# A change to a kernel

A Trainium2 kernel in Tile. Each change is traced through the code before it is run; then its result is given, and at the end why.

## The inputs

From the reference program:

~~~python
kernel_name = 'mk_cond_seq_d2_seqx_r2_c47fb6'
~~~

The reference program's inputs, by name, type and shape:

~~~text
x: float32 [32, 128, 512]
cond_1024: float32 [32, 512]
mask_BxS_bk0: bool [32, 128]
L0_cond_ada_w: float32 [512, 1536]
L0_cond_ada_b: float32 [1536]
L0_cond_ssm_w1: float32 [512, 512]
L0_cond_ssm_b1: float32 [512]
L0_cond_ssm_w2: float32 [512, 512]
L0_cond_ssm_b2: float32 [512]
L0_cond_bwd_w1: float32 [512, 512]
L0_cond_bwd_b1: float32 [512]
L0_cond_bwd_w2: float32 [512, 512]
L0_cond_bwd_b2: float32 [512]
L0_cond_ffada_w: float32 [512, 1536]
L0_cond_ffada_b: float32 [1536]
L0_cond_ff_w1: float32 [512, 1024]
L0_cond_ff_b1: float32 [1024]
L0_cond_ff_w2: float32 [1024, 512]
L0_cond_ff_b2: float32 [512]
L1_cond_ln1_w: float32 [512]
L1_cond_ln1_b: float32 [512]
L1_cond_ln2_w: float32 [512]
L1_cond_ln2_b: float32 [512]
L1_cond_wq: float32 [512, 512]
L1_cond_bq: float32 [512]
L1_cond_wk: float32 [512, 512]
L1_cond_bk: float32 [512]
L1_cond_wv: float32 [512, 512]
L1_cond_bv: float32 [512]
L1_cond_wo: float32 [512, 512]
L1_cond_bo: float32 [512]
L1_cond_wt_attn: float32 [512, 1024]
L1_cond_bt_attn: float32 [1024]
L1_cond_wt_ffn: float32 [512, 1024]
L1_cond_bt_ffn: float32 [1024]
L1_cond_w1: float32 [512, 2048]
L1_cond_b1: float32 [2048]
L1_cond_w2: float32 [2048, 512]
L1_cond_b2: float32 [512]
~~~

## The kernel

This version passes the check below. Parts that the changes do not touch are left out, as marked.

~~~python
import math
from contextlib import ExitStack
import concourse.bass as bass
import concourse.tile as tile
from concourse import mybir
from concourse.masks import make_identity
from concourse._compat import with_exitstack
F32 = mybir.dt.float32
FPR = mybir.dt.float32r
I32 = mybir.dt.int32
BF16 = mybir.dt.bfloat16
U8 = mybir.dt.uint8
U32 = mybir.dt.uint32
AF = mybir.ActivationFunctionType
ALU = mybir.AluOpType
AX = mybir.AxisListType
PSUM = bass.MemoryType.PSUM
DRAM = bass.MemoryType.DRAM
B, S, D = 32, 128, 512
NH, HD = 16, 32
EARLY = 6
LAG = 2
NOSLOT = 8192.0
@with_exitstack
def tile_kernel(ctx: ExitStack, tc: tile.TileContext, a: dict, out: bass.AP):
    nc = tc.nc
    P = 128
    cp = ctx.enter_context(tc.tile_pool(name="const", bufs=1))
    wp = ctx.enter_context(tc.tile_pool(name="w", bufs=40))
    rawp = ctx.enter_context(tc.tile_pool(name="raw", bufs=4))
    xp = ctx.enter_context(tc.tile_pool(name="x", bufs=8))
    sp = ctx.enter_context(tc.tile_pool(name="tmp", bufs=2))
    sm = ctx.enter_context(tc.tile_pool(name="small", bufs=3))
    dp = ctx.enter_context(tc.tile_pool(name="dram", bufs=1, space=DRAM))
    psy = ctx.enter_context(tc.tile_pool(name="psy", bufs=4, space=PSUM))
    psh = ctx.enter_context(tc.tile_pool(name="psh", bufs=2, space=PSUM))
    pst = ctx.enter_context(tc.tile_pool(name="pst", bufs=2, space=PSUM))
    uid = [0]
    mark = {}
    NOSYNC = mybir.DependencyInfo(mybir.DependencyClass.NoSync, mybir.DependencyReason.DATA)
    SYNC = mybir.DependencyInfo(mybir.DependencyClass.Sync, mybir.DependencyReason.DATA)
    def nm(s):
        uid[0] += 1
        return f"{s}_{uid[0]}"
    x_src = [a["x"][b] for b in range(B)]
    def load_x(src, b):
        t = xp.tile([P, D], F32, tag="x", name=nm("x"))
        nc.sync.dma_start(t, src[b])
        return t
    ident = cp.tile([P, P], F32, name="ident")
    make_identity(nc, ident)
    cond = sp.tile([P, D], F32, tag="xh", name="cond")
    nc.sync.dma_start(cond[:B, :], a["cond_1024"])
    abc = tc.alloc_tile_pool(name="abc", bufs=1, reuse_waits="tile")
    mrow = abc.tile([B, P // 4], I32, name="mrow")
    nc.scalar.dma_start(mrow, a["mask_BxS_bk0"])
    mrowf = abc.tile([B, P], F32, name="mrowf")
    nc.vector.tensor_copy(mrowf, mrow.bitcast(U8))
    ones = abc.tile([P, P], F32, name="ones")
    nc.vector.memset(ones, 1.0)
    upper = abc.tile([P, P], F32, name="upper")
    nc.gpsimd.affine_select(upper, ones, pattern=[[1, P]], compare_op=ALU.is_ge, fill=0.0, base=0,
                            channel_multiplier=-1)
    upper_s = abc.tile([B, B], F32, name="upper_s")
    nc.gpsimd.affine_select(upper_s, ones[:B, :B], pattern=[[1, B]], compare_op=ALU.is_ge, fill=0.0, base=-1,
                            channel_multiplier=-1)
    iota_i = sp.tile([P, 4, P], I32, tag="nf", name="iota_i", bufs=3)[:, 0, :]
    nc.gpsimd.iota(iota_i, pattern=[[1, P]], base=0, channel_multiplier=0)
    iota128 = abc.tile([P, P], F32, name="iota128")
    nc.vector.tensor_copy(iota128, iota_i)
    seg_i = abc.tile([P, 2, 4], I32, name="seg_i")
    nc.gpsimd.iota(seg_i, pattern=[[1, 2], [2, 4]], base=0, channel_multiplier=0)
    seg8 = abc.tile([P, 2, 4], F32, name="seg8")
    nc.vector.tensor_copy(seg8, seg_i)
    tok_i = abc.tile([P, 2, B], I32, name="tok_i")
    nc.gpsimd.iota(tok_i[:, 0, :], pattern=[[0, B]], base=0, channel_multiplier=1)
    nc.gpsimd.iota(tok_i[:, 1, :], pattern=[[1, B]], base=0, channel_multiplier=0)
    tok_sb = abc.tile([P, 2, B], BF16, name="tok_sb")
# ... lines 79 to 84 left out
    COL = {}
# ... lines 86 to 89 left out
    cols = cp.tile([P, nvec], F32, name="cols")
    def load_vecs():
        vrow = abc.tile([P, P], F32, name="vrow")
        for name, n in vec_rows:
            nc.sync.dma_start(vrow[COL[name] : COL[name] + n, :], a[name].rearrange("(n p) -> n p", p=P))
        pt = pst.tile([P, 4, P], F32, tag="t", name=nm("pt"))
        nc.tensor.transpose(pt[:, 0, :nvec], vrow[:nvec, :], ident[:nvec, :nvec])
        nc.vector.tensor_copy(cols, pt[:, 0, :nvec])
    last_row = [None]
    def row_bcast(pool, name, tag):
        t = pool.tile([P, D], F32, tag=tag, name=nm("row"), bufs=1)
        last_row[0] = nc.sync.dma_start(t, a[name].unsqueeze(0).to_broadcast([P, D]))
        return t
    mT = pst.tile([P, 4, P], F32, tag="t", name=nm("pt"))
    mTw = nc.tensor.transpose(mT[:, 0, :B], mrowf, ident[:B, :B])
    sil = sp.tile([P, D], F32, tag="xh", name="sil")
    nc.scalar.activation(sil[:B, :], cond[:B, :], AF.Silu)
    sT = cp.tile([P, 4, B], F32, name="sT")
    tT = cp.tile([P, 4, B], F32, name="tT")
    for src, dst in ((sil, sT), (cond, tT)):
        pt = pst.tile([P, 4, P], F32, tag="t", name=nm("pt"))
        for c in range(4):
            with tc.issue_after(mTw.ins):
                nc.tensor.transpose(pt[:, c, :B], src[:B, c * P : (c + 1) * P], ident[:B, :B])
        nc.vector.tensor_copy(dst, pt[:, :, :B])
    last_load = [None]
    def load_raw(src, kc, pool=None, tag="raw"):
        t = (pool or rawp).tile([P, D], F32, tag=tag, name=nm("raw"))
        last_load[0] = nc.sync.dma_start(t, src[kc * P : (kc + 1) * P, :])
        return t
    def ada_load(part, pool=None, tag="raw", wide=False):
        wn, _, _, cb = part
        src = a[wn][:, cb * D : (cb + 1) * D]
        if not wide:
            return [load_raw(src, kc, pool, tag) for kc in range(4)]
        t = pool.tile([P, 4, D], F32, tag=tag, name=nm("raw"))
        last_load[0] = nc.sync.dma_start(t, src.rearrange("(k p) n -> p k n", p=P))
        return [t[:, kc, :] for kc in range(4)]
    def ada_bias(parts):
        brow = sp.tile([P, D], F32, tag="xh", name=nm("brow"))
        for j, (wn, bn, lt, cb) in enumerate(parts):
            last_row[0] = nc.sync.dma_start(
                brow[32 * j : 32 * j + 32, :],
                a[bn][cb * D : (cb + 1) * D].unsqueeze(0).to_broadcast([32, D]),
            )
        return brow
    def ada_mm(parts, ws, steps=None, ps=None):
        if ps is None:
            ps = psy.tile([P, D], F32, tag="y", name=nm("ada"))
        for j, kc in steps or [(j, kc) for j in range(len(parts)) for kc in range(4)]:
            nc.tensor.matmul(
                ps[32 * j : 32 * j + 32, :], parts[j][2][:, kc, :], ws[j][kc],
                start=(kc == 0), stop=(kc == 3), tile_position=(0, 32 * j),
            )
        return ps
    def ada_emb(ps, brow, n, emb=None):
        if emb is None:
            emb = sp.tile([P, D], F32, tag="o", name=nm("emb"), bufs=3)
        nc.vector.tensor_tensor(emb[: 32 * n, :], ps[: 32 * n, :], brow[: 32 * n, :], ALU.add)
        return emb
    def ada_cols(emb, n):
        pt = pst.tile([P, 4, P], F32, tag="t", name=nm("pt"))
        for c in range(4):
            nc.tensor.transpose(
                pt[:, c, : 32 * n], emb[: 32 * n, c * P : (c + 1) * P], ident[: 32 * n, : 32 * n]
            )
        return pt
    def l0_cols(emb, key):
        pt = ada_cols(emb, 3)
        sc = cp.tile([P, 4, B], F32, name="sc" + key)
        sh = cp.tile([P, 4, B], F32, name="sh" + key)
        nc.vector.tensor_scalar_add(sc, pt[:, :, 0:32], 1.0)
        nc.vector.tensor_copy(sh, pt[:, :, 32:64])
        g = dp.tile([B, D], F32, name="gate" + key)
        nc.sync.dma_start(g, emb[64:96, :])
        return sc, sh, g
    L1_ADA = [
        ("L1_cond_wt_attn", "L1_cond_bt_attn", tT, 0), ("L1_cond_wt_attn", "L1_cond_bt_attn", tT, 1),
        ("L1_cond_wt_ffn", "L1_cond_bt_ffn", tT, 0), ("L1_cond_wt_ffn", "L1_cond_bt_ffn", tT, 1),
    ]
    def l1_cols(emb):
        pt = ada_cols(emb, 4)
        res = []
        for i, (wn, bn) in enumerate((("L1_cond_ln1_w", "L1_cond_ln1_b"), ("L1_cond_ln2_w", "L1_cond_ln2_b"))):
            sc1 = sm.tile([P, 4, B], F32, tag="sc1", name=nm("sc1"), bufs=2)
            nc.vector.tensor_scalar_add(sc1, pt[:, :, 64 * i + 32 : 64 * i + 64], 1.0)
            sc = cp.tile([P, 4, B], F32, name=f"scL{i}")
            sh = cp.tile([P, 4, B], F32, name=f"shL{i}")
            wcol = cols[:, COL[wn] : COL[wn] + 4].unsqueeze(2).to_broadcast([P, 4, B])
            bcol = cols[:, COL[bn] : COL[bn] + 4].unsqueeze(2).to_broadcast([P, 4, B])
            nc.vector.tensor_tensor(sc, sc1, wcol, ALU.mult)
            nc.vector.tensor_tensor(sc1, sc1, bcol, ALU.mult)
            nc.vector.tensor_tensor(sh, sc1, pt[:, :, 64 * i : 64 * i + 32], ALU.add)
            res.append((sc, sh))
        return res
    def prep(src, pool=None, tag="w", eng=None, after=None):
        pool = pool or wp
        res = []
        def gen():
            for kc in range(4):
                raw = load_raw(src, kc)
                if after is not None:
                    tc.add_manual_dep(last_load[0].ins, after.ins.name, SYNC, reason="after the gathers")
                hi = pool.tile([P, D], FPR, tag=tag, name=nm("whi"))
                lo = pool.tile([P, D], FPR, tag=tag, name=nm("wlo"))
                nc.scalar.copy(hi, raw)
                (eng or nc.vector).tensor_tensor(lo, raw, hi.bitcast(F32), ALU.subtract)
                res.append((hi, lo))
                yield
        return res, gen()
    def run(g):
        for _ in g:
            pass
    def stats_ops(xs, eps):
        n = len(xs)
        st = sm.tile([P, n, 6], F32, tag=f"st{n}", name=nm("st"))
        mv = sm.tile([P, n, 2], F32, tag=f"mv{n}", name=nm("mv"))
        v = sm.tile([P, n], F32, tag=f"v{n}", name=nm("v"))
        nmean = sm.tile([P, n], F32, tag=f"nm{n}", name=nm("nmean"))
        yi = sm.tile([P, n], I32, tag=f"yi{n}", name=nm("yi"))
        y = yi.bitcast(F32)
        w = sm.tile([P, n], F32, tag=f"nw{n}", name=nm("nw"))
        def ops():
            for i in range(n):
                yield nc.vector.bn_stats(st[:, i, :], xs[i])
                yield nc.vector.bn_aggr(mv[:, i, :], st[:, i, :])
            yield nc.vector.tensor_scalar_add(v, mv[:, :, 1], eps)
            yield nc.vector.tensor_scalar_mul(nmean, mv[:, :, 0], -1.0)
            yield nc.vector.tensor_scalar(yi, v.bitcast(I32), 1, None, ALU.logical_shift_right)
            yield nc.vector.tensor_scalar(yi, yi, -1, 0x5F3759DF, ALU.mult, ALU.add)
            for _ in range(3):
                yield nc.vector.tensor_tensor(w, y, y, ALU.mult)
                yield nc.vector.scalar_tensor_tensor(w, w, -0.5, v, ALU.mult, ALU.mult)
                yield nc.vector.scalar_tensor_tensor(y, w, 1.5, y, ALU.add, ALU.mult)
        return nmean, y, ops()
    def ln_stats(xs, eps):
        nmean, y, ops = stats_ops(xs, eps)
        run(ops)
        return nmean, y
    def in_order(*gens):
        prev = None
        for g, k in gens:
            for _ in range(k):
                i = next(g)
                if prev is not None:
                    tc.add_manual_dep(i.ins, prev.ins.name, NOSYNC, reason="an order that hides latencies")
                prev = i
    def ln(xs, b0, sc, sh, eps, nh, nl, eng=None):
        n = len(xs)
        nmean, y = ln_stats(xs, eps)
        yield
        for i in range(n):
            b = b0 + i
            xh = sp.tile([P, D], F32, tag="xh", name=nm("xh"))
            (eng or nc.gpsimd).tensor_scalar(xh, xs[i], nmean[:, i : i + 1], y[:, i : i + 1], ALU.add, ALU.mult)
            pt = pst.tile([P, 4, P], F32, tag="t", name=nm("pt"))
            for c in range(4):
                nc.tensor.transpose(pt[:, c, :], xh[:, c * P : (c + 1) * P], ident)
            nf = sp.tile([P, 4, P], F32, tag="nf", name=nm("nf"), bufs=3)
            for c in range(4):
                mark["nf"] = nc.scalar.activation(
                    nf[:, c, :], pt[:, c, :], AF.Identity, scale=sc[:, c, b : b + 1], bias=sh[:, c, b : b + 1]
                )
            tok = slice(i * P, (i + 1) * P)
            nc.vector.tensor_copy(nh[:, :, tok], nf)
            mark["nl"] = nc.vector.tensor_tensor(nl[:, :, tok], nf, nh[:, :, tok].bitcast(F32), ALU.subtract)
            yield
    def mlp_chunks(hp, TB, nh, nl, w1, gelu, bcol, parts=1):
        hs = {}
        def chunk(m, pool=psh, tag="h"):
            ph = pool.tile([P, TB], F32, tag=tag, name=nm("ph"))
            u, ms = w1(m // 4), slice((m % 4) * P, (m % 4) * P + P)
            np_ = 1 if m else parts
            for q in range(np_):
                tq = slice(q * TB // np_, (q + 1) * TB // np_)
                n = 0
                for kc in range(4):
                    whi, wlo = u[kc]
                    for l, rr in ((whi, nh), (whi, nl), (wlo, nh)):
                        nc.tensor.matmul(ph[:, tq], l[:, ms], rr[:, kc, tq], start=(n == 0), stop=(n == 11))
                        n += 1
            g = hp.tile([P, TB], F32, tag="g", name=nm("g"), bufs=2)
            mark["gelu"] = nc.scalar.activation(g, ph, gelu, bias=cols[:, bcol[m] : bcol[m] + 1])
            g2 = hp.tile([P, 2, TB], FPR, tag="g2", name=nm("g2"), bufs=4)
# ... lines 274 to 278 left out
    def mlp(TB, chunks, w2, nmc, hooks):
        nb = TB // P
        chunk, hs = chunks
        ys = [psy.tile([P, D], F32, tag="y", name=nm("y")) for _ in range(nb)]
# ... lines 283 to 301 left out
        return ys
    def store(dst, t):
        nc.sync.dma_start(dst, t)
    def colrange(name, n):
        return list(range(COL[name], COL[name] + n))
    abn = [
        tc.alloc_tile_pool(name="abn0", bufs=1, side="right", reuse_waits="tile"),
        tc.alloc_tile_pool(name="abn1", bufs=1, reuse_waits="tile"),
    ]
    abh = tc.alloc_tile_pool(name="abh", bufs=2, reuse_waits="tile")
    def new_n(pool, TB):
        return (
            pool.tile([P, 4, TB], FPR, tag="nh", name=nm("nh")),
            pool.tile([P, 4, TB], FPR, tag="nl", name=nm("nl")),
        )
    mcol = abc.tile([P, B], F32, name="mcol")
    nc.vector.tensor_copy(mcol, mT[:, 0, :B])
    rtot = sm.tile([B, 1], F32, tag="rtot", name="rtot", bufs=1)
    nc.vector.tensor_reduce(rtot, mrowf, AX.X, ALU.add)
    rtb = sp.tile([P, D], F32, tag="xh", name="rtb")[:B, :P]
    nc.vector.tensor_copy(rtb, rtot.to_broadcast([B, P]))
    pp = psh.tile([P, D], F32, tag="h", name=nm("pos"))
    nc.tensor.matmul(pp[:, :B], upper, mcol, start=True, stop=False)
    nc.tensor.matmul(pp[:, :B], rtb, upper_s, start=False, stop=True)
    pn = psh.tile([P, D], F32, tag="h", name=nm("cnt"))
    cntw = nc.tensor.matmul(pn[:, :1], rtb, ones[:B, :1], start=True, stop=True)
    cnt = abc.tile([P, 1], I32, name="cnt")
    nc.vector.tensor_copy(cnt, pn[:, :1])
    slot = abc.tile([P, B], F32, name="slot")
    nc.vector.scalar_tensor_tensor(slot, pp[:, :B], -1.0 - NOSLOT, mcol, ALU.add, ALU.mult)
    slot_i = abc.tile([P, B], I32, name="slot_i")
    nc.vector.tensor_scalar_add(slot_i, slot, NOSLOT)
    part_i = abc.tile([P, 2, B], I32, name="part_i")
    nc.vector.tensor_scalar(part_i[:, 0, :], slot_i, 63, None, ALU.bitwise_and)
    nc.vector.tensor_scalar(part_i[:, 1, :], slot_i, 6, None, ALU.logical_shift_right)
    part = abc.tile([P, 2, B], F32, name="part")
    nc.vector.tensor_copy(part, part_i)
    def token_list():
        rh = abc.tile([P, B, 2, 3, 4], BF16, tag="rh", name=nm("rh"), bufs=1)
        for h in range(2):
            rhw = nc.vector.tensor_tensor(
                rh[:, :, h, 2, :], part[:, 1, :].unsqueeze(2).to_broadcast([P, B, 4]),
                seg8[:, h, :].unsqueeze(1).to_broadcast([P, B, 4]), ALU.is_equal)
        for h in range(2):
            for k in range(2):
                nc.gpsimd.tensor_tensor(
                    rh[:, :, h, k, :], rh[:, :, h, 2, :], tok_sb[:, k, :].unsqueeze(2).to_broadcast([P, B, 4]), ALU.mult)
        pls = [psh.tile([P, D], F32, tag="h", name=nm("pl")) for _ in range(2)]
        for q in range(4):
            oh = sp.tile([P, 8, 64], BF16, tag=("nf", "o")[q // 3], name=nm("onehot"), bufs=3)
            with tc.issue_after(rhw.ins):
                nc.vector.tensor_tensor(
                    oh, iota128[:, :64].unsqueeze(1).to_broadcast([P, 8, 64]),
                    part[:, 0, 8 * q : 8 * q + 8].unsqueeze(2).to_broadcast([P, 8, 64]), ALU.is_equal)
            for k in range(8):
                b = 8 * q + k
                for h in range(2):
                    mark["pl"] = nc.tensor.matmul(
                        pls[h][64 * h : 64 * h + 64, :12], oh[:, k, :], rh[:, b, h, :, :],
                        start=(b == 0), stop=(b == B - 1), tile_position=(0, 64 * h))
        pl = sm.tile([P, 12], F32, tag="pl", name=nm("pl"), bufs=1)
        for h in range(2):
            nc.vector.tensor_copy(pl[64 * h : 64 * h + 64, :], pls[h][64 * h : 64 * h + 64, :12])
        idf = sm.tile([P, 4], F32, tag="idf", name=nm("idf"), bufs=2)
        nc.vector.scalar_tensor_tensor(idf, pl[:, 4:8], float(P), pl[:, 0:4], ALU.mult, ALU.add)
        ids = sm.tile([P, 4], I32, tag="ids", name=nm("ids"), bufs=2)
        nc.vector.tensor_copy(ids, idf)
        bidf = sm.tile([P, 4], F32, tag="bidf", name=nm("bidf"), bufs=2)
        nc.vector.tensor_copy(bidf, pl[:, 4:8])
        sf = sm.tile([P, 4], F32, tag="sf", name=nm("sf"), bufs=2)
        nc.vector.tensor_scalar(sf, pl[:, 8:12], -NOSLOT, NOSLOT, ALU.mult, ALU.add)
        nc.vector.tensor_tensor(sf, sf, idf, ALU.add)
        sids = sm.tile([P, 4], I32, tag="sids", name=nm("sids"), bufs=2)
        last = nc.vector.tensor_copy(sids, sf)
        bsel = sp.tile([P, D], F32, tag="xh", name=nm("bsel")).rearrange("p (i k) -> p i k", i=4)[:, :, :96]
        nc.vector.tensor_tensor(
            bsel.rearrange("p i (r b) -> p i r b", r=3),
            iota128[:, :B].unsqueeze(1).unsqueeze(1).to_broadcast([P, 4, 3, B]),
            bidf.unsqueeze(2).unsqueeze(2).to_broadcast([P, 4, 3, B]), ALU.is_equal)
        pt = pst.tile([P, 4, P], F32, tag="t", name=nm("pt"))
        for i in range(4):
            nc.tensor.transpose(pt[:96, i, :], bsel[:, i, :], ident)
        bT = abc.tile([96, 4, P], FPR, tag="bT", name=nm("bT"))
        bTw = nc.scalar.copy(bT, pt[:96])
        return ids.bitcast(U32), bT, sids.bitcast(U32), last, bTw
    L0_A, L0_FF = ([("L0_cond_" + w + "_w", "L0_cond_" + w + "_b", sT, j) for j in (1, 0, 2)] for w in ("ada", "ffada"))
    wsA = [ada_load(part, wp, "w") for part in L0_A]
    biasA = ada_bias(L0_A)
    with tc.issue_after(cntw.ins):
        psA = ada_mm(L0_A, wsA, [(0, 0), (0, 1)])
    embL = abc.tile([P, D], F32, name="embL")
    def after(load, ins):
        tc.add_manual_dep(load.ins, ins.ins.name, SYNC, reason="leave the DMA queues to the gathers")
    eh = abc.tile([96, D], FPR, name="eh")
    el = abc.tile([96, D], FPR, name="el")
    def gather(dst, src, idx, n):
        return nc.gpsimd.indirect_dma_start(
            out=dst, out_offset=None, in_=src, in_offset=bass.IndirectOffsetOnAxis(ap=idx, axis=0),
            bounds_check=n - 1, oob_is_err=False)
    x_flat = a["x"].rearrange("b s d -> (b s) d")
    x1 = dp.tile([B * S, D], F32, name="x1")
    def gather_x(ids):
        xs = []
        for i in range(4):
            t = xp.tile([P, D], F32, tag="x", name=nm("xg"))
            w = gather(t, x_flat, ids[:, i : i + 1], B * S)
            xs.append(t)
        return xs, w
    def emb_rows(dst, bT, i, k):
        r = slice(32 * k, 32 * k + 32)
        nc.tensor.matmul(dst, bT[r, i, :], eh[r, :], start=True, stop=False, tile_position=(32 * k, 0))
        nc.tensor.matmul(dst, bT[r, i, :], el[r, :], start=False, stop=True, tile_position=(32 * k, 0))
    def sel_norm(xs, bT, nh, nl):
        n = 4
        Es = [[], []]
        for k in range(2):
            for i in range(n):
                if k == 0:
                    E = psy.tile([P, D], F32, tag="y", name=nm("E"))
                elif i < 2:
                    E = pst.tile([P, 4, P], F32, tag="t", name=nm("E")).rearrange("p c t -> p (c t)")
                else:
                    E = psh.tile([P, D], F32, tag="h", name=nm("E"))
                emb_rows(E, bT, i, k)
                Es[k].append(E)
        (nmA, rsA, A), (nmB, rsB, Bg) = (stats_ops(xs[2 * h : 2 * h + 2], 1e-6) for h in range(2))
        nmean, rstd = ([(k[0], k[1])[i // 2][:, i % 2 : i % 2 + 1] for i in range(n)] for k in ((nmA, nmB), (rsA, rsB)))
        xhs = [sp.tile([P, D], F32, tag=("xh", "nf")[i // 2], name=nm("xh"), bufs=2 + i // 2) for i in range(n)]
        def normed():
            for i in range(n):
                yield nc.vector.scalar_tensor_tensor(xhs[i], xs[i], nmean[i], Es[0][i], ALU.add, ALU.mult)
                yield nc.vector.scalar_tensor_tensor(xhs[i], xhs[i], rstd[i], Es[1][i], ALU.mult, ALU.add)
        X = normed()
        in_order((A, 8), (Bg, 2), (A, 3), (Bg, 2), (A, 3), *((Bg, 1), (A, 1)) * 3, *((X, 1), (Bg, 2)) * 4, (Bg, 2), (X, 4))
        for i in range(n):
            xh = xhs[i]
            pt = pst.tile([P, 4, P], F32, tag="t", name=nm("pt"))
            for c in range(4):
                nc.tensor.transpose(pt[:, c, :], xh[:, c * P : (c + 1) * P], ident)
            tok = slice(i * P, (i + 1) * P)
            nc.scalar.copy(nh[:, :, tok], pt)
            last = nc.vector.tensor_tensor(nl[:, :, tok], pt, nh[:, :, tok].bitcast(F32), ALU.subtract)
        return last
    def sel_mlp(nh, nl, xs, bT, sids, hooks, opool, otag, obufs):
        Gs = []
        def gates():
            for i in range(4):
                G = abh.tile([P, D], F32, tag="G", name=nm("G"), bufs=4)
                pg = psh.tile([P, D], F32, tag="h", name=nm("pg"))
                emb_rows(pg, bT, i, 2)
                nc.scalar.copy(G, pg)
                Gs.append(G)
        def bias():
            for i in range(4):
                gr = opool.tile([P, D], F32, tag=otag, name=nm("gr"), bufs=obufs)
                nc.gpsimd.tensor_tensor(gr, Gs[i], rowA[0], ALU.mult)
                nc.gpsimd.tensor_tensor(xs[i], xs[i], gr, ALU.add)
        hooks.setdefault(1, []).append(gates)
        hooks.setdefault(4, []).append(bias)
        chunks = mlp_chunks(abh, 512, nh, nl, lambda u: wA[("ssm_w1", "bwd_w1")[u]], AF.Gelu,
                            colrange("L0_cond_ssm_b1", 4) + colrange("L0_cond_bwd_b1", 4))
        ys = mlp(512, chunks, lambda u: wA[("ssm_w2", "bwd_w2")[u]], 8, hooks)
        ws = []
        for i in range(4):
            nc.vector.tensor_tensor(ys[i], ys[i], Gs[i], ALU.mult)
            t = opool.tile([P, D], F32, tag=otag, name=nm("o"), bufs=obufs)
            nc.vector.tensor_tensor(t, ys[i], xs[i], ALU.add)
            w = nc.gpsimd.indirect_dma_start(
                out=x1[:, :], out_offset=bass.IndirectOffsetOnAxis(ap=sids[:, i : i + 1], axis=0), in_=t,
                in_offset=None, bounds_check=B * S - 1, oob_is_err=False)
            for w0 in ws:
                tc.declare_no_dep(w.ins, w0.ins, reason="the rows of different slots are different")
            ws.append(w)
        return ws
    ids0, bT0, sids0, sidw, bTw = token_list()
    with tc.issue_after(mark["pl"].ins):
        ada_mm(L0_A, wsA, [(0, 2), (0, 3)] + [(j, kc) for j in (1, 2) for kc in range(4)], psA)
    embA = ada_emb(psA, biasA, 3)
    nc.vector.tensor_scalar_add(embA[0:32, :], embA[0:32, :], 1.0)
    nc.scalar.copy(eh, embA[:96, :])
    nc.vector.tensor_tensor(el, embA[:96, :], eh.bitcast(F32), ALU.subtract)
    xs0, xg0 = gather_x(ids0)
    nA = new_n(abn[0], 512)
    def table(func, after):
        t = sm.tile([P, 4], F32, tag="warm", name=nm("warm"), bufs=1)
        with tc.issue_after(after.ins):
            return nc.scalar.activation(t, ident[:, :4], func)
    table(AF.Gelu, bTw)
    nl0 = sel_norm(xs0, bT0, *nA)
    wA = {}
    def prepA(k):
        wA[k], g = prep(a["L0_cond_" + k], eng=nc.gpsimd if k != "bwd_w1" else None,
                        after=xg0)
        with tc.issue_after(xg0.ins), tc.issue_after(nl0.ins):
            run(g)
    prepA("ssm_w1")
    prepA("ssm_w2")
    load_vecs()
    wsB = []
    for part_, tag in zip(L0_FF, ("nh", "nl")):
        with tc.issue_after(last_load[0].ins):
            wsB.append(ada_load(part_, abn[1], tag, wide=True))
            after(last_load[0], xg0)
    with tc.issue_after(last_load[0].ins):
        wsB.append(ada_load(L0_FF[2], xp, "x"))
        biasB = ada_bias(L0_FF)
    adas = {"B": l0_cols(ada_emb(ada_mm(L0_FF, wsB), biasB, 3), "B")}
    def copy_x(m):
        with tc.issue_after((last_row if m == 0 else last_load)[0].ins):
            for k in (range(4) if m == 0 else range(3 * m + 1, 3 * m + 4)):
                nc.sync.dma_start(x1[k * 256 : (k + 1) * 256, :], x_flat[k * 256 : (k + 1) * 256, :])
    x2 = [dp.tile([P, D], F32, name=f"x2_{b}") for b in range(B)]
    x3 = [dp.tile([P, D], F32, name=f"x3_{b}") for b in range(B)]
    def unitsB():
        return [a["L0_cond_ff_w1"][:, 0:512], a["L0_cond_ff_w2"][0:512, :],
                a["L0_cond_ff_w1"][:, 512:1024], a["L0_cond_ff_w2"][512:1024, :]]
    def unitsC():
        return [a["L1_cond_" + k] for k in ("wq", "wk", "wv", "wo")]
    def unitsD():
        r = []
        for u in range(4):
            r.append(a["L1_cond_w1"][:, u * 512 : (u + 1) * 512])
            r.append(a["L1_cond_w2"][u * 512 : (u + 1) * 512, :])
        return r
    wB, wC, wD = [], [], []
    uB, uC, uD = unitsB(), unitsC(), unitsD()
    def prep_into(lst, src, pool=None, tag="w", eng=None):
        def f():
            res, g = prep(src, pool, tag, eng)
            lst.append(res)
            run(g)
        return f
    def rows():
        r = row_bcast(abh, "L0_cond_ssm_b2", "rowA")
        after(last_row[0], xg0)
        r2 = row_bcast(abh, "L0_cond_bwd_b2", "rowB")
        after(last_row[0], xg0)
        with tc.issue_after(nl0.ins):
            nc.vector.tensor_tensor(r, r, r2, ALU.add)
        rowA.append(r)
    rowA = []
    hooks = {m: [lambda m=m: copy_x(m)] for m in range(1, 5)}
    copy_x(0)
    def after_gelu(f):
        def g():
            with tc.issue_after(mark["gelu"].ins):
                f()
        return g
    hooks[0] = [after_gelu(lambda: prepA("bwd_w1"))]
    hooks[1] += [after_gelu(lambda: prepA("bwd_w2")), rows]
    hooks[3].append(prep_into(wB, uB[0]))
    wsL, biasL = [], []
    def loadL():
        with tc.issue_after(last_load[0].ins):
            wsL.append(ada_load(L1_ADA[0], abn[1], "nh", wide=True))
            wsL.append(ada_load(L1_ADA[1], abn[1], "nl", wide=True))
            wsL.append(ada_load(L1_ADA[2], xp, "x"))
            wsL.append(ada_load(L1_ADA[3]))
            biasL.append(ada_bias(L1_ADA))
    hooks[4].append(loadL)
    scat = sel_mlp(*nA, xs0, bT0, sids0, hooks, sp, "o", 3)
    with tc.issue_after(mark["mm"].ins):
        ada_emb(ada_mm(L1_ADA, wsL), biasL[0], 4, embL)
    n_sel = nc.values_load(cnt[0:1, 0:1], min_val=0, max_val=B * S,
                           skip_runtime_bounds_check_because="a count of 4096 mask entries")
    with tc.For_i(512, n_sel, 512) :
        nc.vector.tensor_scalar_add(seg8, seg8, 8.0)
        idsL, bTL, sidsL, _, _ = token_list()
        xsL, _ = gather_x(idsL)
        nL = new_n(abn[0], 512)
        sel_norm(xsL, bTL, *nL)
        for w in sel_mlp(*nL, xsL, bTL, sidsL, {}, abh, "g", 2):
            for w0 in scat:
                tc.declare_no_dep(w.ins, w0.ins, reason="the rows of different slots are different")
    x_last = [None]
    def load_x1(b):
        t = xp.tile([P, D], F32, tag="x", name=nm("x"))
        x_last[0] = ld = nc.sync.dma_start(t, x1[b * P : (b + 1) * P, :])
        for w in scat:
            tc.add_manual_dep(ld.ins, w.ins.name, SYNC, reason="the rows of the selected tokens")
        return t
    xc, nC = {}, {}
    def ln2(src, i, cp_, pool, sc, sh, store_n, store_x):
        if cp_ == 0:
            store_n[i] = new_n(pool, 256)
            store_x[i] = []
        b = 2 * i + cp_
        x_t = load_x(src, b)
        store_x[i].append(x_t)
        nh, nl = store_n[i]
        tok = slice(cp_ * P, cp_ * P + P)
        run(ln([x_t], b, sc, sh, 1e-5, nh[:, :, tok], nl[:, :, tok]))
    x_cur = [load_x1(i) for i in range(4)]
    n_cur = new_n(abn[0], 512)
    for b0, b1 in ((0, 1), (1, 4)):
        run(ln(x_cur[b0:b1], b0, adas["B"][0], adas["B"][1], 1e-6, *(n[:, :, b0 * P : b1 * P] for n in n_cur), eng=nc.vector))
    ln0_last = mark["nl"]
    with tc.issue_after(x_last[0].ins):
        prep_into(wB, uB[1], eng=nc.gpsimd)()
    table(AF.Gelu_apprx_tanh, mark["nf"])
    rowB = row_bcast(abh, "L0_cond_ff_b2", "rowB")
    with tc.issue_after(last_load[0].ins):
        x_next = [load_x1(4 + i) for i in range(4)]
    for i in range(8):
        hooks = {}
        def add(m, f):
            hooks.setdefault(m, []).append(f)
        if i == 0:
            for u in (2, 3):
                add(u - 2, after_gelu(prep_into(wB, uB[u], eng=nc.gpsimd)))
        if i == 1:
            add(1, lambda: adas.__setitem__("L1", l1_cols(embL)))
        if i == 3:
            add(2, prep_into(wC, uC[0]))
        if i == 7:
            abn[0].release()
            cn = tc.alloc_tile_pool(name="cn", bufs=2, side="right", reuse_waits="tile")
            for k in range(4):
                add(4 + k, lambda k=k: ln2(x2, k // 2, k % 2, cn, *adas["L1"][0], nC, xc))
            add(4, prep_into(wC, uC[1]))
            add(4 + LAG, prep_into(wC, uC[2]))
            add(8, prep_into(wC, uC[3]))
        if i < 7:
            nn, xs = new_n(abn[(i + 1) % 2], 512), x_next
            g = ln(xs, (i + 1) * 4, adas["B"][0], adas["B"][1], 1e-6, *nn)
            def step(g=g):
                with tc.issue_after(ln0_last.ins):
                    next(g, None)
            for m in (1, 4, 5, 6, 7):
                add(m, step)
        Gs = []
        for bi in range(4):
            G = abh.tile([P, D], F32, tag="G", name=nm("G"), bufs=4)
            with tc.issue_after(x_last[0].ins):
                nc.sync.dma_start(G, adas["B"][2][i * 4 + bi : i * 4 + bi + 1, :].to_broadcast([P, D]))
            Gs.append(G)
        chunks = mlp_chunks(abh, 512, *n_cur, lambda u: wB[2 * u], AF.Gelu_apprx_tanh, colrange("L0_cond_ff_b1", 8),
                            1 if i else 2)
        ys = mlp(512, chunks, lambda u: wB[2 * u + 1], 8, hooks)
        for bi in range(4):
            t = sp.tile([P, D], F32, tag="o", name=nm("o"), bufs=3)
            nc.vector.tensor_tensor(t, ys[bi], rowB, ALU.add)
            nc.vector.tensor_tensor(t, t, Gs[bi], ALU.mult)
            nc.gpsimd.tensor_tensor(t, t, x_cur[bi], ALU.add)
            store(x2[i * 4 + bi], t)
        if i < 7:
            n_cur, x_cur = nn, xs
            if i < 6:
                x_next = [load_x1((i + 2) * 4 + k) for k in range(4)]
# ... lines 651 to 654 left out
    cqk = tc.alloc_tile_pool(name="cqk", bufs=2, reuse_waits="tile")
    cpool = tc.alloc_tile_pool(name="cpool", bufs=2, side="right", reuse_waits="tile")
# ... lines 657 to 660 left out
    SCALE = 1.0 / math.sqrt(HD)
    NB2 = B // 2
    q_, k_, v_, o_ = {}, {}, {}, {}
    def qk_half(i, h):
        if h == 0:
            q_[i] = cqk.tile([P, 4, 256], F32, tag="q", name=nm("q"))
            k_[i] = cqk.tile([P, 4, 256], F32, tag="k", name=nm("k"))
            v_[i] = []
        nh, nl = nC[i]
        for wu, bn, dst in ((wC[0], "L1_cond_bq", q_[i]), (wC[1], "L1_cond_bk", k_[i])):
            ph = psh.tile([P, 2, 256], F32, tag="h", name=nm("ph"))
# ... lines 672 to 685 left out
    def v_half(i, h):
        nh, nl = nC[i]
        ph = psh.tile([P, D], F32, tag="h", name=nm("ph"))
        tok = slice(h * P, h * P + P)
        n = 0
        for kc in range(4):
# ... lines 692 to 695 left out
        v = cpool.tile([P, D], F32, tag="v", name=nm("v"), bufs=5)
        nc.vector.tensor_tensor(v, ph, bvr, ALU.add)
        v_[i].append(v)
    def scores(i, h):
        Ss = [psy.tile([P, 4, P], F32, tag="y", name=nm("S")) for _ in range(4)]
# ... lines 701 to 709 left out
        p = cpool.tile([P, 4, 4, P], F32, tag="p", name=nm("p"), bufs=2)
        mx = sm.tile([P, 4, 4], F32, tag="mx", name=nm("mx"))
        ss = sm.tile([P, 4, 4], F32, tag="ss", name=nm("ss"))
# ... lines 713 to 722 left out
    def av(i, h, p):
        if h == 0:
            o_[i] = (cpool.tile([P, 4, 256], FPR, tag="oh", name=nm("oh"), bufs=1),
                     cpool.tile([P, 4, 256], FPR, tag="ol", name=nm("ol"), bufs=1))
        oh, ol = o_[i]
        pa = psh.tile([P, 4, P], F32, tag="h", name=nm("pa"))
        for cc in range(2):
            for b in range(2):
                cb = cc * 2 + b
                pt = pst.tile([P, 4, P], F32, tag="t", name=nm("pt"))
                for j in range(4):
                    nc.tensor.transpose(pt[:, j, :], p[:, j, cb, :], ident)
                pT = sp.tile([P, 4, P], F32, tag="nf", name=nm("pT"), bufs=3)
# ... lines 736 to 748 left out
    def oproj(i):
        oh, ol = o_.pop(i)
        for b in range(2):
            tok = slice(b * P, b * P + P)
            ph = psh.tile([P, D], F32, tag="h", name=nm("ph"))
# ... lines 754 to 759 left out
            t = sp.tile([P, D], F32, tag="o", name=nm("o"), bufs=3)
# ... lines 761 to 795 left out
    dn = tc.alloc_tile_pool(name="dpool", bufs=2, reuse_waits="tile")
    def chunksD(i):
        return mlp_chunks(dn, 256, *nD[i], lambda u: wD[2 * u], AF.Gelu, colrange("L1_cond_b1", 16))
# ... lines 799 to 808 left out
    for u in range(5, 8):
        pool = tc.alloc_tile_pool(name=f"wx{u}", bufs=8, reuse_waits="tile")
        wx.append(pool)
        prep_into(wD, uD[u], pool, "w")()
    for i in range(NB2):
        hooks = {}
# ... lines 815 to 818 left out
        for bi in range(2):
            t = sp.tile([P, D], F32, tag="o", name=nm("o"), bufs=3)
# ... lines 821 to 827 left out
_INS = [
# ... lines 829 to 837 left out
def kernel(**inputs):
# ... lines 839 to 843 left out
    for name in _INS:
# ... lines 845 to 848 left out
        args[name] = nc.dram_tensor(
            f"in_{name}_dram", v.shape, mybir.dt.from_np(v.dtype), kind="ExternalInput"
        ).ap()
    out = nc.dram_tensor("out_0_dram", (B, S, D), F32, kind="ExternalOutput").ap()
# ... lines 853 to 857 left out
~~~

## The check

Each version is built for the chip and then run in the instruction-level simulator with its race detector on. The run must end, and the outputs must be finite and agree with the reference within bounds. A version can fail by a data race, a semaphore race, a deadlock, NaN or inf, wrong values, a read of memory that it has not written, or a refusal by the build. The simulator fills memory that was never written with NaN and refuses most reads of bytes that still belong to an earlier tile. Tile gives a tile its slot at its first write; tiles of one tag take their slots in the order in which the code first writes them, while other ready work may be reordered; a deadlock over slots is found when the kernel is built. The race detector takes semaphore waits and drains, with what follows from them, as order. Queue order serves between TensorE's matmuls and transposes, except in the row-tile case below; on another engine it does not order a compute instruction's write after an earlier compute instruction's read, whatever the distance. It also counts as data races, when nothing orders them, two engines on one PSUM bank and 32-partition quadrant, reads included; two matmuls from different row tiles of one tiling mode into one bank and quadrant; and two Pool instructions in which different Q7 cores both read or both write the same 16 partitions, the cores being counted from each operand's start partition. A wait on an engine's compute instruction covers its earlier compute instructions. Most reads of SBUF or PSUM bytes last written under another tensor's name are refused, padding included.

## Change 1, to the kernel above

~~~diff
--- before.py
+++ after.py
@@ -20,6 +20,7 @@
 NH, HD = 16, 32
 EARLY = 6
 LAG = 2
+LOADL = 5
 NOSLOT = 8192.0
 @with_exitstack
 def tile_kernel(ctx: ExitStack, tc: tile.TileContext, a: dict, out: bass.AP):
@@ -135,8 +136,8 @@
         return brow
     def ada_mm(parts, ws, steps=None, ps=None):
         if ps is None:
-            ps = psy.tile([P, D], F32, tag="y", name=nm("ada"))
-        for j, kc in steps or [(j, kc) for j in range(len(parts)) for kc in range(4)]:
+            ps = psh.tile([P, D], F32, tag="h", name=nm("ada"))
+        for j, kc in steps or [(j, kc) for kc in range(4) for j in range(len(parts))]:
             nc.tensor.matmul(
                 ps[32 * j : 32 * j + 32, :], parts[j][2][:, kc, :], ws[j][kc],
                 start=(kc == 0), stop=(kc == 3), tile_position=(0, 32 * j),
@@ -226,8 +227,7 @@
         nmean, y, ops = stats_ops(xs, eps)
         run(ops)
         return nmean, y
-    def in_order(*gens):
-        prev = None
+    def in_order(*gens, prev=None):
         for g, k in gens:
             for _ in range(k):
                 i = next(g)
@@ -346,7 +346,7 @@
             for k in range(2):
                 nc.gpsimd.tensor_tensor(
                     rh[:, :, h, k, :], rh[:, :, h, 2, :], tok_sb[:, k, :].unsqueeze(2).to_broadcast([P, B, 4]), ALU.mult)
-        pls = [psh.tile([P, D], F32, tag="h", name=nm("pl")) for _ in range(2)]
+        pl = psh.tile([P, D], F32, tag="h", name=nm("pl"))
         for q in range(4):
             oh = sp.tile([P, 8, 64], BF16, tag=("nf", "o")[q // 3], name=nm("onehot"), bufs=3)
             with tc.issue_after(rhw.ins):
@@ -357,13 +357,11 @@
                 b = 8 * q + k
                 for h in range(2):
                     mark["pl"] = nc.tensor.matmul(
-                        pls[h][64 * h : 64 * h + 64, :12], oh[:, k, :], rh[:, b, h, :, :],
+                        pl[64 * h : 64 * h + 64, :12], oh[:, k, :], rh[:, b, h, :, :],
                         start=(b == 0), stop=(b == B - 1), tile_position=(0, 64 * h))
-        pl = sm.tile([P, 12], F32, tag="pl", name=nm("pl"), bufs=1)
-        for h in range(2):
-            nc.vector.tensor_copy(pl[64 * h : 64 * h + 64, :], pls[h][64 * h : 64 * h + 64, :12])
         idf = sm.tile([P, 4], F32, tag="idf", name=nm("idf"), bufs=2)
-        nc.vector.scalar_tensor_tensor(idf, pl[:, 4:8], float(P), pl[:, 0:4], ALU.mult, ALU.add)
+        nc.vector.tensor_scalar_mul(idf, pl[:, 4:8], float(P))
+        nc.vector.tensor_tensor(idf, pl[:, 0:4], idf, ALU.add)
         ids = sm.tile([P, 4], I32, tag="ids", name=nm("ids"), bufs=2)
         nc.vector.tensor_copy(ids, idf)
         bidf = sm.tile([P, 4], F32, tag="bidf", name=nm("bidf"), bufs=2)
@@ -373,27 +371,32 @@
         nc.vector.tensor_tensor(sf, sf, idf, ALU.add)
         sids = sm.tile([P, 4], I32, tag="sids", name=nm("sids"), bufs=2)
         last = nc.vector.tensor_copy(sids, sf)
-        bsel = sp.tile([P, D], F32, tag="xh", name=nm("bsel")).rearrange("p (i k) -> p i k", i=4)[:, :, :96]
+        bsel = sp.tile([P, D], F32, tag="xh", name=nm("bsel")).rearrange("p (i k) -> p i k", i=4)
         nc.vector.tensor_tensor(
-            bsel.rearrange("p i (r b) -> p i r b", r=3),
-            iota128[:, :B].unsqueeze(1).unsqueeze(1).to_broadcast([P, 4, 3, B]),
-            bidf.unsqueeze(2).unsqueeze(2).to_broadcast([P, 4, 3, B]), ALU.is_equal)
+            bsel.rearrange("p i (r b) -> p i r b", r=4),
+            iota128[:, :B].unsqueeze(1).unsqueeze(1).to_broadcast([P, 4, 4, B]),
+            bidf.unsqueeze(2).unsqueeze(2).to_broadcast([P, 4, 4, B]), ALU.is_equal)
         pt = pst.tile([P, 4, P], F32, tag="t", name=nm("pt"))
         for i in range(4):
-            nc.tensor.transpose(pt[:96, i, :], bsel[:, i, :], ident)
-        bT = abc.tile([96, 4, P], FPR, tag="bT", name=nm("bT"))
-        bTw = nc.scalar.copy(bT, pt[:96])
+            nc.tensor.transpose(pt[:, i, :], bsel[:, i, :], ident)
+        bT = abc.tile([P, 4, P], FPR, tag="bT", name=nm("bT"))
+        bTw = nc.scalar.copy(bT, pt)
         return ids.bitcast(U32), bT, sids.bitcast(U32), last, bTw
     L0_A, L0_FF = ([("L0_cond_" + w + "_w", "L0_cond_" + w + "_b", sT, j) for j in (1, 0, 2)] for w in ("ada", "ffada"))
-    wsA = [ada_load(part, wp, "w") for part in L0_A]
+    wsA = [[], [], []]
+    for kc in range(4):
+        for ws, (wn, _, _, cb) in zip(wsA, L0_A):
+            ws.append(load_raw(a[wn][:, cb * D : (cb + 1) * D], kc, wp, "w"))
+    L0_A, wsA = ([v[j] for j in (0, 0, 1, 2)] for v in (L0_A, wsA))
     biasA = ada_bias(L0_A)
+    stepsA = [(j, kc) for kc in range(4) for j in range(4)]
     with tc.issue_after(cntw.ins):
-        psA = ada_mm(L0_A, wsA, [(0, 0), (0, 1)])
+        psA = ada_mm(L0_A, wsA, stepsA[:4], psy.tile([P, D], F32, tag="y", name=nm("ada")))
     embL = abc.tile([P, D], F32, name="embL")
     def after(load, ins):
         tc.add_manual_dep(load.ins, ins.ins.name, SYNC, reason="leave the DMA queues to the gathers")
-    eh = abc.tile([96, D], FPR, name="eh")
-    el = abc.tile([96, D], FPR, name="el")
+    eh = abc.tile([P, D], FPR, name="eh")
+    el = abc.tile([P, D], FPR, name="el")
     def gather(dst, src, idx, n):
         return nc.gpsimd.indirect_dma_start(
             out=dst, out_offset=None, in_=src, in_offset=bass.IndirectOffsetOnAxis(ap=idx, axis=0),
@@ -408,14 +411,16 @@
             xs.append(t)
         return xs, w
     def emb_rows(dst, bT, i, k):
-        r = slice(32 * k, 32 * k + 32)
-        nc.tensor.matmul(dst, bT[r, i, :], eh[r, :], start=True, stop=False, tile_position=(32 * k, 0))
-        nc.tensor.matmul(dst, bT[r, i, :], el[r, :], start=False, stop=True, tile_position=(32 * k, 0))
-    def sel_norm(xs, bT, nh, nl):
+        if k == 0:
+            return nc.tensor.matmul(dst, bT[:64, i, :], eh[:64, :], start=True, stop=True, tile_position=(0, 0))
+        r = slice(32 * k + 32, 32 * k + 64)
+        nc.tensor.matmul(dst, bT[r, i, :], eh[r, :], start=True, stop=False, tile_position=(r.start, 0))
+        nc.tensor.matmul(dst, bT[r, i, :], el[r, :], start=False, stop=True, tile_position=(r.start, 0))
+    def sel_norm(xs, bT, nh, nl, prev=None):
         n = 4
         Es = [[], []]
-        for k in range(2):
-            for i in range(n):
+        for i in range(n):
+            for k in range(2):
                 if k == 0:
                     E = psy.tile([P, D], F32, tag="y", name=nm("E"))
                 elif i < 2:
@@ -432,7 +437,8 @@
                 yield nc.vector.scalar_tensor_tensor(xhs[i], xs[i], nmean[i], Es[0][i], ALU.add, ALU.mult)
                 yield nc.vector.scalar_tensor_tensor(xhs[i], xhs[i], rstd[i], Es[1][i], ALU.mult, ALU.add)
         X = normed()
-        in_order((A, 8), (Bg, 2), (A, 3), (Bg, 2), (A, 3), *((Bg, 1), (A, 1)) * 3, *((X, 1), (Bg, 2)) * 4, (Bg, 2), (X, 4))
+        in_order((A, 8), (Bg, 2), (A, 3), (Bg, 2), (A, 3), *((Bg, 1), (A, 1)) * 3, *((X, 1), (Bg, 2)) * 4, (Bg, 2), (X, 4),
+                 prev=prev)
         for i in range(n):
             xh = xhs[i]
             pt = pst.tile([P, 4, P], F32, tag="t", name=nm("pt"))
@@ -475,11 +481,12 @@
         return ws
     ids0, bT0, sids0, sidw, bTw = token_list()
     with tc.issue_after(mark["pl"].ins):
-        ada_mm(L0_A, wsA, [(0, 2), (0, 3)] + [(j, kc) for j in (1, 2) for kc in range(4)], psA)
-    embA = ada_emb(psA, biasA, 3)
-    nc.vector.tensor_scalar_add(embA[0:32, :], embA[0:32, :], 1.0)
-    nc.scalar.copy(eh, embA[:96, :])
-    nc.vector.tensor_tensor(el, embA[:96, :], eh.bitcast(F32), ALU.subtract)
+        ada_mm(L0_A, wsA, stepsA[4:], psA)
+    embA = ada_emb(psA, biasA, 4)
+    nc.vector.tensor_scalar_add(embA[:64, :], embA[:64, :], 1.0)
+    nc.scalar.copy(eh, embA)
+    nc.vector.tensor_tensor(eh[32:64, :], embA[32:64, :], eh[32:64, :].bitcast(F32), ALU.subtract)
+    elw = nc.vector.tensor_tensor(el[64:, :], embA[64:, :], eh[64:, :].bitcast(F32), ALU.subtract)
     xs0, xg0 = gather_x(ids0)
     nA = new_n(abn[0], 512)
     def table(func, after):
@@ -487,7 +494,7 @@
         with tc.issue_after(after.ins):
             return nc.scalar.activation(t, ident[:, :4], func)
     table(AF.Gelu, bTw)
-    nl0 = sel_norm(xs0, bT0, *nA)
+    nl0 = sel_norm(xs0, bT0, *nA, elw)
     wA = {}
     def prepA(k):
         wA[k], g = prep(a["L0_cond_" + k], eng=nc.gpsimd if k != "bwd_w1" else None,
@@ -497,17 +504,15 @@
     prepA("ssm_w1")
     prepA("ssm_w2")
     load_vecs()
-    wsB = []
-    for part_, tag in zip(L0_FF, ("nh", "nl")):
+    wsB, biasB, adas = [], [], {}
+    def loadB():
         with tc.issue_after(last_load[0].ins):
-            wsB.append(ada_load(part_, abn[1], tag, wide=True))
-            after(last_load[0], xg0)
-    with tc.issue_after(last_load[0].ins):
-        wsB.append(ada_load(L0_FF[2], xp, "x"))
-        biasB = ada_bias(L0_FF)
-    adas = {"B": l0_cols(ada_emb(ada_mm(L0_FF, wsB), biasB, 3), "B")}
+            wsB.append(ada_load(L0_FF[0], abn[1], "nh", wide=True))
+            wsB.append(ada_load(L0_FF[1], abn[1], "nl", wide=True))
+            wsB.append(ada_load(L0_FF[2], xp, "x"))
+            biasB.append(ada_bias(L0_FF))
     def copy_x(m):
-        with tc.issue_after((last_row if m == 0 else last_load)[0].ins):
+        with tc.issue_after(last_load[0].ins):
             for k in (range(4) if m == 0 else range(3 * m + 1, 3 * m + 4)):
                 nc.sync.dma_start(x1[k * 256 : (k + 1) * 256, :], x_flat[k * 256 : (k + 1) * 256, :])
     x2 = [dp.tile([P, D], F32, name=f"x2_{b}") for b in range(B)]
@@ -553,15 +558,17 @@
     wsL, biasL = [], []
     def loadL():
         with tc.issue_after(last_load[0].ins):
-            wsL.append(ada_load(L1_ADA[0], abn[1], "nh", wide=True))
-            wsL.append(ada_load(L1_ADA[1], abn[1], "nl", wide=True))
-            wsL.append(ada_load(L1_ADA[2], xp, "x"))
-            wsL.append(ada_load(L1_ADA[3]))
+            for part_ in L1_ADA:
+                wsL.append(ada_load(part_, wp, "w"))
             biasL.append(ada_bias(L1_ADA))
-    hooks[4].append(loadL)
+    hooks[2].append(loadB)
+    hooks.setdefault(LOADL, []).append(loadL)
     scat = sel_mlp(*nA, xs0, bT0, sids0, hooks, sp, "o", 3)
     with tc.issue_after(mark["mm"].ins):
-        ada_emb(ada_mm(L1_ADA, wsL), biasL[0], 4, embL)
+        embB = ada_emb(ada_mm(L0_FF, wsB), biasB[0], 3)
+        psL = ada_mm(L1_ADA, wsL)
+    adas["B"] = l0_cols(embB, "B")
+    ada_emb(psL, biasL[0], 4, embL)
     n_sel = nc.values_load(cnt[0:1, 0:1], min_val=0, max_val=B * S,
                            skip_runtime_bounds_check_because="a count of 4096 mask entries")
     with tc.For_i(512, n_sel, 512) :
~~~

### Trace

1. Diff in order.
   - `LOADL = 5`: a new constant.
   - `ada_mm`: default PSUM tile moves from `psy`/"y" to `psh`/"h"; step order becomes kc outer, j inner.
   - `in_order`: takes a `prev` argument.
   - `token_list`: the two `pls` tiles become one "h" tile `pl`; the SBUF tile `pl` goes; `idf` becomes two Vector instructions; `bsel` has 4 repeats, `bT` 128 partitions.
   - `wsA`: loaded kc-major into `wp`/"w"; `L0_A` and `wsA` widened to parts (0,0,1,2); `stepsA`; `psA` explicitly in `psy`.
   - `eh`, `el`: 128 partitions. `emb_rows` k=0 is one K=64 matmul.
   - `sel_norm`: i outer, k inner; `prev=elw`.
   - `embA` chain: 4 groups, `eh[32:64]` rewritten in place, `el[64:]`.
   - FF ada loads become `loadB`, in hook 2; `copy_x` issues after `last_load`.
   - `loadL`: all four parts in `wp`/"w", in hook `LOADL`. The ada multiplications follow `sel_mlp`.

2. `ada_mm`. Can the interleaved groups clear each other's bits? Part j writes `ps[32 * j : 32 * j + 32, :]` at `tile_position=(0, 32 * j)`, one quadrant each. The Trainium skill's PSUM page says `first_mm` clears the bank only in the quadrants written, so `start=(kc == 0)` of part 1 leaves part 0 alone. All are row tile 0, so no row-tile conflict arises.

3. `pl` in one bank. h=0 writes partitions 0-63, h=1 writes 64-127, both row tile 0; the quadrants are disjoint. The readers are `idf`, `bidf` and `sf`, all Vector. `tensor_tensor(idf, pl[:, 0:4], idf, ALU.add)` has one PSUM input and one SBUF input, so the rule of at most one PSUM tensor input is kept. The value is 128*pl[4:8] + pl[0:4], as before. The "h" pool has two slots; `pl` is released after `sf`.

4. `bsel`, `bT`. The view has 4*32 = 128 columns per i, and 4*128 = 512 fills the tile. Each transpose is 128x128 into `pt[:, i, :]`, one full bank over the four. Row 32r+b of `bT` is the one-hot of batch b, for r = 0..3.

5. `wsA`. The loop appends for kc 0..3 to each of three lists, 12 "w" tiles. The generator's iterable `(L0_A, wsA)` is evaluated before the assignment, so both become 4-lists with entries 0 and 1 the same. `stepsA[:4]` is (0..3, kc 0), each with start; `stepsA[4:]` is kc 1..3, stop at 3. Every group is complete.

6. `embA` and `eh`. Groups: rows 0-31 and 32-63 both scale, 64-95 shift, 96-127 gate. `tensor_scalar_add(embA[:64, :], ...)` adds 1 to both copies. `eh` is the rounded copy; then rows 32-63 become embA − eh, the low part. Both inputs start at partition 32, so the different-quadrant hazard does not apply; `elw` has both at 64. Is `el[:64]`, never written, ever read? `emb_rows` k=0 reads only `eh[:64]` and `bT[:64]`, giving hi + lo in one K=64 product. k=1 gives `r` = 64:96, k=2 gives 96:128, inside the written part of `el`. Values are right.

7. `sel_norm` PSUM. The tiles are 4 "y", 2 "t", 2 "h", eight banks in all, each with its own bank. k=0 uses row tile 0 and k=1 row tile 64, into different banks, so no collision between row tiles. `psA`'s "y" slot frees after `embA`, which precedes `eh`. Does `prev=elw` close a cycle? `elw` needs `psA`, `biasA` and `eh`; none needs the stats of `xs0`. No cycle.

8. `loadB`, hook 2. It takes `abn[1]` "nh" and "nl" (one slot each, otherwise first used after the loop), four "x" tiles beside the four of `xs0` (4+4 = 8 slots), and `biasB` in "xh". These readers are `ada_mm(L0_FF, wsB)` and `ada_emb` before the loop, so everything frees. `biasB` and `biasL` are the two "xh" slots at once, both freed before the loop by the two `ada_emb` calls.

9. `loadL`, hook 5: `wsL.append(ada_load(part_, wp, "w"))` four times, without `wide`, so `[load_raw(src, kc, pool, tag) for kc in range(4)]`: 16 tiles of "w". The question is whether the pool's 40 slots can hold them. "w" tiles by first write:
   - `wsA`: 12 (running total 12).
   - `prepA("ssm_w1")`: hi and lo for 4 kc, 8 (20).
   - `prepA("ssm_w2")`: 8 (28).
   - `prepA("bwd_w1")`, hook 0: 8 (36).
   - `prepA("bwd_w2")`, hook 1: 8 (44); 4 of them reuse `wsA` slots.
   - `prep_into(wB, uB[0])`, hook 3: `pool=None` gives `wp`, tag "w", 8 (52); these use the remaining 8 of `wsA`.
   - `loadL`, hook 5: 16 (68).

10. Which of these are free when `loadL` writes? The 12 of `wsA` are dead after `psA`, and all 12 slots have been taken again: 4 + 8 = 12. Live: 32 of `wA` + 8 of `wB[0]` = 40. Free: 0.

11. When does a `wA` tile die? The loop `with tc.For_i(512, n_sel, 512)` calls `sel_mlp(*nL, xsL, bTL, sidsL, {}, abh, "g", 2)`, whose `mlp_chunks` gets `lambda u: wA[("ssm_w1", "bwd_w1")[u]]` and whose `mlp` gets the w2 lambda. The printed `whi, wlo = u[kc]` followed by `nc.tensor.matmul(ph[:, tq], l[:, ms], ...)` reads the w1 tiles inside the loop. The w2 reads are in the part of `mlp` left out. A release depends on all accessors, so the w1 tiles cannot be released before the loop; the same follows for w2 where they are read. `wB[0]` is read by `lambda u: wB[2 * u]` for i = 0..7, after the loop.

12. Even if the unseen `mlp` read no w2 in the loop, it would be odd code: `lambda u: wA[("ssm_w2", "bwd_w2")[u]]` is its only weight argument. With w2 held, none of the 16 `wsL` tiles can get a slot before the loop ends.

13. Can the readers of `wsL` wait until after the loop? `psL = ada_mm(L1_ADA, wsL)` and `ada_emb(psL, biasL[0], 4, embL)` are written before `values_load` and the `For_i`, outside the loop body; so are the DMAs. The DMAs wait for a release that comes only after the loop, while the loop's first "h" tile, `pl` of `token_list`, follows in tag order the first write of `psL`, which reads what those DMAs load. That is a cycle over slots. Before the change `loadL` used `abn[1]`, "x" and "raw", none of them held across the loop, so this cycle is new.

14. Remaining places. `copy_x` after `last_load` only adds an order on the SP queue, and those loads are issued earlier. `psh` for `psB` and `psL` needs two "h" slots, both free once the gelus have read theirs. Neither adds a fault.

15. Weighing: the arithmetic and PSUM placement hold; the "w" pool has no slot free for the 16 `wsL` tiles on any schedule, because 32 `wA` and 8 `wB[0]` tiles fill the 40 slots over the loop. The forecast is that the build finds a deadlock over slots at the first write of `wsL`. The left-out body of `mlp` decides only when hook 5 runs and where w2 is read.

Verdict before the run: it deadlocks (chance of passing: 4 in 100).

### Result

The version deadlocked.

~~~text
DeadlockException: Deadlock detected!
Tile raw_174_877 (needed by I-878, InstDMACopy from kernel.py::119) is waiting for a slot of tag 'w' of pool 'w' (bufs=40); all of that tag's slots are held by whi_103_604, whi_106_610, whi_109_616, whi_112_622, whi_118_649, whi_121_655, whi_124_661, whi_127_667, whi_153_780, whi_156_786, whi_159_792, whi_162_798, whi_71_452, whi_74_458, whi_77_464, whi_80_470, whi_83_476, whi_86_482, whi_89_488, whi_92_494, wlo_104_605, wlo_107_611, wlo_110_617, wlo_113_623, wlo_119_650, wlo_122_656, wlo_125_662, wlo_128_668, wlo_154_781, wlo_157_787, wlo_160_793, wlo_163_799, wlo_72_453, wlo_75_459, wlo_78_4 [cut]
If the tiles on a line above must be live at the same time, raise bufs= for their tag or give some of them another tag.
  line 860, in kernel: with tile.TileContext(nc, schedule_with_timeline_sim=True) as tc:
~~~

## Trying a fix

Steps 9 to 13 found this fault: `raw_174_877`, the first tile of `loadL`, lacks one of the 40 "w" slots, and the `whi`/`wlo` names in the cut list match the 32 `wA` and 8 `wB[0]` tiles. `loadL` needs tags not held over the loop.

~~~diff
--- before.py
+++ after.py
@@ -559,6 +559,8 @@
     def loadL():
         with tc.issue_after(last_load[0].ins):
-            for part_ in L1_ADA:
-                wsL.append(ada_load(part_, wp, "w"))
+            wsL.append(ada_load(L1_ADA[0], abn[1], "nh", wide=True))
+            wsL.append(ada_load(L1_ADA[1], abn[1], "nl", wide=True))
+            wsL.append(ada_load(L1_ADA[2], xp, "x"))
+            wsL.append(ada_load(L1_ADA[3]))
             biasL.append(ada_bias(L1_ADA))
     hooks[2].append(loadB)
~~~

No "w" slot is asked for any more. "nh" and "nl" free after `ada_mm(L0_FF, wsB)`, which needs nothing from `wsL`; four of eight "x" slots free there too, and "raw" has four slots free after `uB[0]`. The new risk is that these loads stand before those matmuls in the code, so other ready work must pass them. No printed instruction before the matmuls is ordered behind `loadL`, so a cycle looks unlikely; a second, hidden fault remains possible. Chance of passing: 83 in 100.

The patched version passed the check.

The run confirms that `loadL` builds once its tiles leave "w"; it was not run on a chip. The patch cures the fault. It gives up the "w" placement: the loads into "nh" and "nl" wait until `ada_mm(L0_FF, wsB)` has read `loadB`'s tiles. The split over the four destinations was tested only as a whole. Raising `bufs=40` to 56 would give each of the 16 tiles its own slot; that was not run, and whether the space suffices is not shown.

## Why change 1 failed

The rule comes from the check and the message: tiles that live together must fit the slots of their tag. A tile written before a loop and read in it keeps its slot over that loop; so does one read after it where that read depends on the loop, as with `wB[0]` here, since other ready work may be reordered. Before the change, `loadL` wrote to `abn[1]`, "x" and "raw", whose earlier tiles have their last readers ahead of the loop.

On a chip. The build stops while the instructions are being ordered, so no program exists and nothing reaches a chip.

The trace in hindsight. Steps 9 to 13 decide the case. The patched version supports step 13's remark on the earlier tags: `loadL` still runs in hook 5, its readers still stand before the loop, and only the destinations moved.

Whether `mlp` reads the w2 units in the loop rested on left-out lines, as did the point at which hook 5 runs. The printed part of the holder list has 20 `whi` tiles, five units of four, so the high halves of both w2 units were still held; their readers are not shown.

To carry over. When loads move to a shared tag ahead of a loop, count the tiles of that tag still read in or after the loop, and compare that plus the new tiles that must be live at the same time with `bufs`.
